# Expert loop: activation transposes confined to one PSUM bank, and the in-loop attention mixing (shares and product buffer) moved from SBUF into the other bank

A Trainium2 kernel in raw Bass, reviewed for correctness before it was run.

## The reference

~~~python
import numpy as np
import jax
import jax.numpy as jnp
def _softmax(x, axis=-1):
    return jax.nn.softmax(x, axis=axis)
def _gelu(x):
    return jax.nn.gelu(x, approximate=True)
def _silu(x):
    return jax.nn.silu(x)
def _sigmoid(x):
    return jax.nn.sigmoid(x)
def _layernorm(x, axis=-1, eps=1e-05):
    m = jnp.mean(x, axis=axis, keepdims=True)
    v = jnp.var(x, axis=axis, keepdims=True)
    return (x - m) / jnp.sqrt(v + eps)
def _scatter_add(tgt, idx, src, axis=0):
    return tgt.at[idx].add(src)
def _segment_sum(src, seg, n):
    return jax.ops.segment_sum(src, seg, n)
kernel_name = 'mk_prb_d1_jaxref_r8_3d9be5'
def setup_inputs(seed: int=0):
    np.random.seed(seed)
    _w = jnp.asarray
    def _L0_attn_setup():
        import jax, jax.numpy as jnp
        import numpy as np
        HEADS = 16
        key = jax.random.key(seed)
        k1, k2, k3, k4 = jax.random.split(key, 4)
        C, T, E = (8, 512, 128)
        D = E // HEADS
        x = jax.random.normal(k1, (C, T, E), dtype=jnp.float32)
        Wq = jax.random.normal(k2, (D, D), dtype=jnp.float32) * (1.0 / np.sqrt(D))
        Wk = jax.random.normal(k3, (D, D), dtype=jnp.float32) * (1.0 / np.sqrt(D))
        Wv = jax.random.normal(k4, (D, D), dtype=jnp.float32) * (1.0 / np.sqrt(D))
        return {'x': x, 'Wq': Wq, 'Wk': Wk, 'Wv': Wv}
    _L0_attn_in = _L0_attn_setup()
    def _L0_ffn_setup():
        import jax, jax.numpy as jnp
        import numpy as np
        DIM = 128
        INTER = 176
        N_EXPERTS = 16
        TOPK = 2
        N_SHARED = 2
        SHARED_INTER = N_SHARED * INTER
        ROUTE_SCALE = 1.0
        key = jax.random.key(seed)
        ks = jax.random.split(key, 16)
        s = 0.02
        return {'x': jax.random.normal(ks[0], (2, 256, DIM), dtype=jnp.float32), 'gate_w': jax.random.normal(ks[1], (DIM, N_EXPERTS), dtype=jnp.float32) * s, 'gate_b': jnp.zeros((N_EXPERTS,), dtype=jnp.float32), 'w1': jax.random.normal(ks[2], (N_EXPERTS, DIM, INTER), dtype=jnp.float32) * s, 'b1': jnp.zeros((N_EXPERTS, INTER), dtype=jnp.float32), 'w3': jax.random.normal(ks[3], (N_EXPERTS, DIM, INTER), dtype=jnp.float32) * s, 'b3': jnp.zeros((N_EXPERTS, INTER), dtype=jnp.float32), 'w2': jax.random.normal(ks[4], (N_EXPERTS, INTER, DIM), dtype=jnp.float32) * s, 'b2': jnp.zeros((N_EXPERTS, DIM), dtype=jnp.float32), 'sw1': jax.random.normal(ks[5], (DIM, SHARED_INTER), dtype=jnp.float32) * s, 'sb1': jax.random.normal(ks[6], (SHARED_INTER,), dtype=jnp.float32) * s, 'sw3': jax.random.normal(ks[7], (DIM, SHARED_INTER), dtype=jnp.float32) * s, 'sb3': jax.random.normal(ks[8], (SHARED_INTER,), dtype=jnp.float32) * s, 'sw2': jax.random.normal(ks[9], (SHARED_INTER, DIM), dtype=jnp.float32) * s, 'sb2': jax.random.normal(ks[10], (DIM,), dtype=jnp.float32) * s}
    _L0_ffn_in = _L0_ffn_setup()
    _d = {'L0_attn_x': _L0_attn_in['x'], 'L0_attn_Wq': _L0_attn_in['Wq'], 'L0_attn_Wk': _L0_attn_in['Wk'], 'L0_attn_Wv': _L0_attn_in['Wv'], 'L0_ffn_gate_w': _L0_ffn_in['gate_w'], 'L0_ffn_gate_b': _L0_ffn_in['gate_b'], 'L0_ffn_w1': _L0_ffn_in['w1'], 'L0_ffn_b1': _L0_ffn_in['b1'], 'L0_ffn_w3': _L0_ffn_in['w3'], 'L0_ffn_b3': _L0_ffn_in['b3'], 'L0_ffn_w2': _L0_ffn_in['w2'], 'L0_ffn_b2': _L0_ffn_in['b2'], 'L0_ffn_sw1': _L0_ffn_in['sw1'], 'L0_ffn_sb1': _L0_ffn_in['sb1'], 'L0_ffn_sw3': _L0_ffn_in['sw3'], 'L0_ffn_sb3': _L0_ffn_in['sb3'], 'L0_ffn_sw2': _L0_ffn_in['sw2'], 'L0_ffn_sb2': _L0_ffn_in['sb2']}
    _x0 = _d['L0_attn_x']
    _d['L0_attn_x'] = jax.random.normal(jax.random.fold_in(jax.random.key(seed), 1), (16, 256, 128), dtype=_x0.dtype)
    del _x0
    return _d
def reference(L0_attn_x, L0_attn_Wq, L0_attn_Wk, L0_attn_Wv, L0_ffn_gate_w, L0_ffn_gate_b, L0_ffn_w1, L0_ffn_b1, L0_ffn_w3, L0_ffn_b3, L0_ffn_w2, L0_ffn_b2, L0_ffn_sw1, L0_ffn_sb1, L0_ffn_sw3, L0_ffn_sb3, L0_ffn_sw2, L0_ffn_sb2):
    def _L0_attn_ref(x, Wq, Wk, Wv):
        import jax, jax.numpy as jnp
        import numpy as np
        HEADS = 16
        C, T, E = x.shape
        H = HEADS
        D = E // H
        xr = x.reshape(C, T, H, D)
        q = jnp.einsum('cthd,ed->cthe', xr, Wq)
        k = jnp.einsum('cthd,ed->cthe', xr, Wk)
        v = jnp.einsum('cthd,ed->cthe', xr, Wv)
        diag_scores = jnp.einsum('cthd,cthd->cth', q, k) / jnp.sqrt(jnp.asarray(E, x.dtype))
        probs = jax.nn.softmax(diag_scores, axis=0)
        vsum = v.sum(axis=1)
        attn = probs[..., None] * vsum[:, None, :, :]
        return attn.reshape(C, T, E)
    def _L0_ffn_ref(x, gate_w, gate_b, w1, b1, w3, b3, w2, b2, sw1, sb1, sw3, sb3, sw2, sb2):
        import jax, jax.numpy as jnp
        import numpy as np
        DIM = 128
        INTER = 176
        N_EXPERTS = 16
        TOPK = 2
        N_SHARED = 2
        SHARED_INTER = N_SHARED * INTER
        ROUTE_SCALE = 1.0
        shape = x.shape
        xf = x.reshape(-1, DIM)
        logits = xf @ gate_w + gate_b
        scores = jax.nn.softmax(logits.astype(jnp.float32), axis=-1)
        top_vals, top_idx = jax.lax.top_k(scores, TOPK)
        weights = (top_vals * ROUTE_SCALE).astype(x.dtype)
        cw = (jax.nn.one_hot(top_idx, N_EXPERTS, dtype=x.dtype) * weights[..., None]).sum(axis=1)
        h = jnp.einsum('td,edh->teh', xf, w1) + b1
        g = jnp.einsum('td,edh->teh', xf, w3) + b3
        a = jax.nn.silu(h) * g
        y = jnp.einsum('teh,ehd,te->td', a, w2, cw) + cw @ b2
        z = jax.nn.silu(xf @ sw1 + sb1) * (xf @ sw3 + sb3) @ sw2 + sb2
        return (y + z).reshape(shape)
    x = L0_attn_x
    xn = _layernorm(x, axis=-1)
    x = x + _L0_attn_ref(xn, L0_attn_Wq, L0_attn_Wk, L0_attn_Wv) + _L0_ffn_ref(xn, L0_ffn_gate_w, L0_ffn_gate_b, L0_ffn_w1, L0_ffn_b1, L0_ffn_w3, L0_ffn_b3, L0_ffn_w2, L0_ffn_b2, L0_ffn_sw1, L0_ffn_sb1, L0_ffn_sw3, L0_ffn_sb3, L0_ffn_sw2, L0_ffn_sb2)
    return x
_drawn_inputs = setup_inputs
def setup_inputs(seed=0):
    import zlib
    import numpy as np
    out = dict(_drawn_inputs(seed))
    spreads = {'L0_ffn_gate_b': (0.0, 0.8),
     'L0_ffn_b1': (0.0, 0.8),
     'L0_ffn_b3': (0.0, 0.8),
     'L0_ffn_b2': (0.0, 0.8)}
    factors = {'L0_ffn_gate_w': 7.468,
     'L0_ffn_w1': 8.0,
     'L0_ffn_w3': 8.0,
     'L0_ffn_w2': 8.0,
     'L0_ffn_sw1': 8.0,
     'L0_ffn_sb1': 8.0,
     'L0_ffn_sw3': 8.0,
     'L0_ffn_sb3': 8.0,
     'L0_ffn_sw2': 8.0,
     'L0_ffn_sb2': 18.143}
    for name, (base, spread) in spreads.items():
        noise = np.random.default_rng([zlib.crc32(name.encode()), seed]).standard_normal(out[name].shape)
        drawn = base * np.exp(spread * noise) if base else spread * noise
        out[name] = jnp.asarray(drawn.astype(out[name].dtype))
    for name, factor in factors.items():
        out[name] = (out[name] * factor).astype(out[name].dtype)
    return out
~~~

## The kernel before

This version passed the check below.

Parts that the change does not touch are left out, as marked.

~~~python
import concourse.bass as bass
from concourse import mybir
from contextlib import ExitStack
ALU = mybir.AluOpType
ACT = mybir.ActivationFunctionType
AX = mybir.AxisListType
F32 = mybir.dt.float32
F32R = mybir.dt.float32r
BF16 = mybir.dt.bfloat16
I32 = mybir.dt.int32
U32 = mybir.dt.uint32
P = 128
C, T = 16, 256
N = C * T
NT = N // P
GT = 4
NG = NT // GT
GW = GT * P
QT = 2 * GT
POOLED = (4, 5)
HT = NT // 2
H, D = 16, 8
NE, F = 16, 176
FH = F // 2
FP = 96
SP3 = 112
F2 = 2 * F
SF = 352
SCH = [(0, 128), (128, 128), (256, 96)]
NB = len(SCH)
NS = (2 * N + NE * (P - 1)) // P
UN = 12
HELD = 4
ROW = P + 16
TOK, CWT = P + 1, P + 2
RS = N // P + 1
ND = NS - 2 * N // P
NSL = NE * RS + ND
NZ = NE + ND
CL, NC = 2, NT // 2
YX = 8
DONE = (HT, HT + 8, HT + 12, HT + 14, NT)
LV = len(DONE) + 1
TAIL = tuple((c, 2) for c in range(0, C - 2, 2)) + ((C - 2, 1), (C - 1, 1))
LOOP_ADDS = (0, 1, 2, 3, 4)
TAIL_PE = 5
TAIL_DVE = (6, 7, 8)
ADD_AT = (58, 59, 61, 62, 64, 65, 67, 68, 70, 71, 73, 74, 76, 77, 79, 80, 81, 81, 82, 82)
COVER = tuple((2 * t * P + NE * (P - 1)) // P for t in DONE)
FETCH = {59: 0, 61: 1, 63: 2, 65: 3, 74: 4, 76: 5}
FINAL = {6: 3, 7: 4, 8: 5}
LOOPED = 60
NW = 11
KEPT = 4
RAW = 8
ATT_AT = tuple(3 + 5 * (n // 2) + 2 * (n % 2) for n in range(16))
ATT_LOOP = 8
WP = P - 1
EARLY = ((2, 3), (5, 6))
EG = 7
G_BANK = (4, 7)
PACE_UP = {0: 4, 1: 5, 4: 6, 14: 8, 18: 9, 20: 10, 23: 11, 25: 12, 27: 13, 42: 16, 43: 17, 48: 18, 49: 19, 54: 20, 56: 21, 58: 22, 59: 23, 62: 24}
PACE_Y = {12: 1, 17: 2, 22: 3, 28: 4, 29: 5, 34: 6, 35: 7, 37: 8}
PACE_W = {21: 1, 24: 2, 26: 3, 31: 4, 40: 5, 44: 6, 50: 7, 53: 8, 57: 9, 60: 10}
PACE_Z = {10: 1, 16: 2, 39: 4, 46: 5, 52: 6}
EPS = 1e-5
BIG = 3.0e38
WQ = NE * F2 // NW
NBIAS = NE * F2
K_ID, K_BLK, K_U, K_ONE = 0, 128, 256, 384
K_REV = 512
K_SLOT = K_REV + NE
K_EOFF = K_SLOT + 1
K_TOK = K_EOFF + NE
K_TOK2 = K_TOK + NT
K_PAD = K_TOK2 + NT
K_FOLD = K_PAD + NZ
K_RND = K_FOLD + P
K_STEP = K_RND + LV * NE
K_GW = K_STEP + LV * NE
K_GB = K_GW + NE
K_SB = K_GB + NE
K_HL = K_SB + 2 * NB
K_FIN = K_HL + NE
K_FINB = K_FIN + UN
KW = K_FINB + UN
WARM = 9
NY = 2 * N + NZ * P
class Chain:
    def __init__(self, eng, sem):
        self.eng, self.sem, self.base, self.n = eng, sem, 0, 0
    def did(self, ins):
        ins.then_inc(self.sem, 1)
        self.n += 1
    def sync(self, ins=None):
        if ins is not None:
            self.did(ins)
        self.eng.wait_ge(self.sem, self.base + self.n)
    def turn(self, start, it, per):
        self.base, self.n = start + it * per, 0
    def after(self, total):
        self.base, self.n = 0, total
def build(nc, d):
    ctx = ExitStack()
    with ctx:
        def sb(name, shape, dt=F32):
            return ctx.enter_context(nc.sbuf_tensor(name, shape, dt))
        def sem(name):
            return ctx.enter_context(nc.semaphore(name))
        xslot = nc.dram_tensor("xslot", (NSL * P, ROW), F32).ap()
        ydram = nc.dram_tensor("ydram", (NY, P), F32).ap()
        vdram = nc.dram_tensor("vdram", (1, C * P), F32).ap()
        bdram = nc.dram_tensor("bdram", (2, NBIAS), F32).ap()
# ... lines 114 to 116 left out
        X = sb("X", [P, NT, P])
        XR = sb("XR", [P, NT, ROW])
# ... lines 119 to 125 left out
        fzb = sb("fzb", [P, NZ * ROW])
        fz = fzb[:]
        xsum = sb("xsum", [P, C])
        wbd = sb("wbd", [P, 3, P])
# ... lines 130 to 146 left out
        sd = sb("sd", [P, C, 2 * H])
        pr = sb("pr", [P, C, 2 * H])
        alt = sb("alt", [P, NT, 2])
        mbf = sb("mbf", [P, 2, NE, HT], BF16)
        cum = sb("cum", [P, 2, NE, HT], BF16)
        gate = sb("gate", [P, 8, NT * NE])
        lg, ex, lg2, m1, m2, eq = (gate[:, k].rearrange("p (t e) -> p t e", e=NE) for k in range(6))
        keep = gate[:, 7, 0:NE * HT].rearrange("p (e t) -> p e t", t=HT)
        Vb = gate[:, 0:4].rearrange("p k w -> p (k w)").rearrange("p (c e) -> p c e", c=C)
        sm = sb("sm", [P, 8, NT])
        se = gate[:, 6, 0:3 * LV * NE].rearrange("p (k w) -> p k w", k=3)
        mxa = sb("mxa", [P, 2 * H])
        ntl = sb("ntl", [P, LV * NE], I32)
        idx = sb("idx", [P, 2, NT], I32)
        ge = gate[0:NS, 5, 0:3 * LV * NE].rearrange("p (k w) -> p k w", k=3)
        sz = sb("sz", [P, LV * NE])
        slf = sb("slf", [NS, 2])
        emi = sb("emi", [2, NS], I32)
        padr = sb("padr", [1, NE], I32)
        fin = sb("fin", [1, len(FINAL) * UN], I32)
        finf = sb("finf", [1, len(FINAL) * UN])
        sS = sb("sS", [P, 2, NB, GW])
        sG = w13l[:].bitcast(F32)[:, 0:2 * NB * GW].rearrange("p (b c w) -> p b c w", b=2, c=NB)
        vS = sb("vS", [C, P])
        def landing(c, w):
            flat, n = (XR[:].rearrange("p t r -> p (t r)"), c) if c < YX else (xnT, c - YX)
            return flat[:, n * 2 * CL * P:(n + w) * 2 * CL * P].rearrange("p (t k e) -> p t k e", k=2, e=P)
        RX = fw[:, 0:UN * ROW].rearrange("p (u r) -> p u r", r=ROW)
        mixed = fz[:, 0:4 * P].rearrange("p (b w) -> p b w", b=2)
        prod_w = prod[:].rearrange("p b w -> p (b w)")
        sg = prod_w[:, 2 * P:2 * P + 2 * F].rearrange("p (b w) -> p b w", b=2)
        ra = prod_w[:, 2 * P + 2 * F:2 * P + 4 * F].rearrange("p (b w) -> p b w", b=2)
        Wk = fw[:, UN * ROW:UN * ROW + (UN + 4) * P]
        yb = Wk[:, 0:UN * P].rearrange("p (u e) -> p u e", e=P)
        raT = Wk[0:FH + 1, UN * P:(UN + 4) * P].rearrange("p (b w) -> p b w", b=2)
        PS = ctx.enter_context(nc.psum_tensor("PS", [P, 8, 512], F32))
        MX, MX2, R1, R2, SUM, CW1, CW2 = range(7)
        ident = kc[:, K_ID:K_ID + P]
        rev_b = kc[:, K_REV:K_REV + NE].rearrange("p (a e) -> p a e", a=1).to_broadcast([P, HT, NE])
        def over_e(col):
            return col.rearrange("p (t a) -> p t a", a=1).to_broadcast([P, HT, NE])
        l_x = [sem(f"l_x{g}") for g in range(NG)]
        l_kc, l_ws, l_sw, l_s2, l_w13, l_w2, l_b = (sem(n) for n in ("l_kc", "l_ws", "l_sw", "l_s2", "l_w13", "l_w2", "l_b"))
        cd, ca, cp = sem("cd"), sem("ca"), sem("cp")
        k_fz, k_bf, k_wbd, k_mbd, k_bh, k_bl, k_keep, k_warm = (sem(n) for n in ("k_fz", "k_bf", "k_wbd", "k_mbd", "k_bh", "k_bl", "k_keep", "k_warm"))
        d_bst, d_bup, d_fill, d_vs, d_vb = (sem(n) for n in ("d_bst", "d_bup", "d_fill", "d_vs", "d_vb"))
        s_var, s_std, s_rs, s_xn, s_xp, s_tp, s_xt = (sem(n) for n in ("s_var", "s_std", "s_rs", "s_xn", "s_xp", "s_tp", "s_xt"))
        s_gl, s_y, s_pr, s_m2 = (sem(n) for n in ("s_gl", "s_y", "s_pr", "s_m2"))
        s_lg, s_dl, s_ds, s_exg, s_exa, s_v, s_vs = (sem(n) for n in ("s_lg", "s_dl", "s_ds", "s_exg", "s_exa", "s_v", "s_vs"))
        s_cum, s_tot, s_rk, s_em, s_idx, s_cw, s_pad, s_sl, s_slt = (
            sem(n) for n in ("s_cum", "s_tot", "s_rk", "s_em", "s_idx", "s_cw", "s_pad", "s_sl", "s_slt"))
        s_up, s_sg, s_si, s_sm, s_z, s_za = (sem(n) for n in ("s_up", "s_sg", "s_si", "s_sm", "s_z", "s_za"))
        s_at, s_ax = sem("s_at"), sem("s_ax")
        r_am, r_ax = sem("r_am"), sem("r_ax")
        k_s1, k_r1 = (sem(n) for n in ("k_s1", "k_r1"))
        d_sc = [[[sem(f"d_sc{k}{h}{q}") for q in range(2)] for h in range(2)] for k in range(2)]
        d_rx = [sem(f"d_rx{u}") for u in range(UN)]
        d_y = [sem(f"d_y{u}") for u in range(UN)]
        r_tp, r_xh, r_xl, r_up, r_sg, r_a, r_at, r_att, r_dn, r_y = (
            sem(n) for n in ("r_tp", "r_xh", "r_xl", "r_up", "r_sg", "r_a", "r_at", "r_att", "r_dn", "r_y"))
        d_yl = [sem(f"d_yl{i}") for i in range(len(TAIL))]
        d_o = sem("d_o")
        r_f, r_fs = sem("r_f"), sem("r_fs")
        s_fin, s_l1, s_l2 = sem("s_fin"), sem("s_l1"), sem("s_l2")
        p_gate = sem("p_gate")
        s_w, s_wh, s_wl = sem("s_w"), sem("s_wh"), sem("s_wl")
        s_f1, s_f2 = sem("s_f1"), sem("s_f2")
        x_v = d["x"].rearrange("(c p b) e -> p c (b e)", p=P, b=CL)
        out_v = d["out"].rearrange("(c p b) e -> p c (b e)", p=P, b=CL)
        y_v = ydram[0:2 * N, :].rearrange("(p t k) e -> p t k e", t=NT, k=2)
        xs_v = xslot.rearrange("(s p) r -> s p r", p=P)
        def steps(run, between={}):
            for j in range(-1, NS + 4):
                if j in between:
                    between[j]()
                run(j)
        def has(j):
# ... lines 224 to 226 left out
        def _(sp):
# ... lines 228 to 234 left out
            sp.dma_start(sw13[:], d["sw13"]).then_inc(l_sw, 16)
            for g in range(4, NG):
                load_x(g)
            sp.dma_start(wbd[:].rearrange("p a b -> p (a b)"), d["wqk"]).then_inc(l_ws, 16)
# ... lines 239 to 241 left out
            sp.wait_ge(k_fz, 2)
            fz_v = fz.rearrange("p (q r) -> p q r", r=ROW)
            sp.dma_start(xs_v[NE * RS:NSL].rearrange("s p r -> p s r"), fz_v[:, NE:NZ, :]).then_inc(d_fill, 16)
            sp.dma_start(w13, d["w13"]).then_inc(l_w13, 16)
            sp.dma_start(w2, d["w2"]).then_inc(l_w2, 16)
# ... lines 247 to 253 left out
            for e in range(NE):
                sp.reg_load(pad, padr[0:1, e:e + 1])
                row = sp.snap(pad, min_val=e * RS * P, max_val=e * RS * P + N)
                sp.dma_start(xslot[bass.ds(row, P), :], fz_v[:, e, :]).then_inc(d_fill, 16)
            sp.wait_ge(d_vs, 16)
            sp.wait_ge(s_idx, 4)
            sp.wait_ge(s_cw, 4)
            sp.dma_start(Vb.rearrange("p c e -> p (c e)"), vdram.to_broadcast([P, C * P])).then_inc(d_vb, 16)
            sp.wait_ge(d_bst, 32)
            sp.wait_ge(d_fill, 16 + 16 * NE)
            sp.dma_start(w13h[WP:P, :].bitcast(F32), bdram[0:1, :]).then_inc(d_bup, 16)
            sp.wait_ge(s_sm, 2 * NB)
# ... lines 266 to 327 left out
        def _(pool):
# ... lines 329 to 332 left out
            pool.memset(keep[:, :, 0:1], 0.0).then_inc(k_keep, 1)
            pool.memset(fz, 0.0).then_inc(k_fz, 1)
            pool.memset(XR[:, :, CWT + 1:ROW], 0.0)
            pool.memset(XR[:, :, P:P + 1], 1.0)
# ... lines 337 to 340 left out
            pool.wait_ge(k_fz, 1)
            pool.tensor_copy(fz.rearrange("p (s r) -> p s r", r=ROW)[:, :, TOK:TOK + 1].bitcast(I32),
                             kc[:, K_PAD:K_PAD + NZ].bitcast(I32).rearrange("p (s a) -> p s a", a=1)).then_inc(k_fz, 1)
            ch.did(pool.tensor_copy(XR[:, :, TOK:TOK + 1].bitcast(I32),
# ... lines 345 to 350 left out
            for g in POOLED:
                pool.wait_ge(s_rs, g // 2 + 1)
                for t in range(g * GT, (g + 1) * GT):
                    ins = pool.tensor_scalar(XR[:, t, 0:P], X[:, t, :], mv[:, t, 0:1], rstd[:, t:t + 1],
                                             ALU.subtract, ALU.mult)
                ins.then_inc(s_xp, 1)
            ch.sync()
            n = 0
# ... lines 359 to 388 left out
        def _(dve):
            ch = Chain(dve, cd)
            def stats(g):
                dve.wait_ge(l_x[g], 16)
                for t in range(g * GT, (g + 1) * GT):
                    ins = dve.bn_stats(st[:, t, :], X[:, t, :])
                ch.sync(ins)
                for t in range(g * GT, (g + 1) * GT):
                    ins = dve.bn_aggr(mv[:, t, :], st[:, t, :])
                ins.then_inc(s_var, 1)
            def invert(q):
                dve.wait_ge(s_std, q + 1)
                v = rstd[:, q * QT:(q + 1) * QT]
                dve.reciprocal(v, v).then_inc(s_rs, 1)
            def norm(g):
                dve.wait_ge(s_rs, g // 2 + 1)
                for t in range(g * GT, (g + 1) * GT):
                    ins = dve.tensor_scalar(XR[:, t, 0:P], X[:, t, :], mv[:, t, 0:1], rstd[:, t:t + 1],
                                            ALU.subtract, ALU.mult)
                ins.then_inc(s_xn, 1)
            def half(h):
                return slice(h * HT, (h + 1) * HT)
            def flat(v, h):
                return v[:, half(h)].rearrange("p t e -> p (t e)")
            def first(h):
                v = half(h)
                at = PS[:, G_BANK[h], 0:HT * NE].rearrange("p (t e) -> p t e", e=NE)
                dve.wait_ge(s_gl, (h + 1) * NG // 2)
                ch.sync(dve.tensor_reduce(sm[:, MX, v], at, AX.X, ALU.max))
                dve.tensor_tensor(lg[:, v], at, over_e(sm[:, MX, v]), ALU.subtract).then_inc(s_dl, 1)
# ... lines 419 to 423 left out
                ch.sync(dve.scalar_tensor_tensor(out=flat(lg2, h), in0=flat(m1, h), scalar=-BIG, in1=flat(lg, h),
                                                 op0=ALU.mult, op1=ALU.add))
            def second(h):
                v = half(h)
# ... lines 428 to 431 left out
            def third(h):
# ... lines 433 to 435 left out
                ch.sync(dve.tensor_tensor(mbf[:, h], m1[:, v].rearrange("p t e -> p e t"),
                                          m2[:, v].rearrange("p t e -> p e t"), ALU.add))
            def weigh(h):
                v = half(h)
                dve.wait_ge(s_exg, 2 * h + 2)
                ch.sync(dve.tensor_reduce(sm[:, SUM, v], ex[:, v], AX.X, ALU.add))
                dve.reciprocal(XR[:, v, CWT:CWT + 1], sm[:, SUM, v].rearrange("p (t a) -> p t a", a=1)).then_inc(s_cw, 1)
                dve.wait_ge(s_cw, 2 * h + 1)
                dve.tensor_tensor(alt[:, v, 1:2], sm[:, CW2, v].rearrange("p (t a) -> p t a", a=1),
                                  XR[:, v, CWT:CWT + 1], ALU.mult).then_inc(s_cw, 1)
            def rank(h):
                dve.wait_ge(k_keep, 1)
                dve.tensor_tensor_scan(cum[:, h].rearrange("p e t -> p (e t)"), keep.rearrange("p e t -> p (e t)"),
                                       mbf[:, h].rearrange("p e t -> p (e t)"), 0.0, ALU.mult, ALU.add).then_inc(s_cum, 1)
            def index(k, h):
                v = half(h)
# ... lines 452 to 488 left out
            def slot_table():
# ... lines 490 to 492 left out
                dve.wait_ge(s_tot, 1)
                dve.tensor_tensor(padr[:], PS[0:1, 4, (LV - 1) * NE:LV * NE], kc[0:1, K_EOFF:K_EOFF + NE], ALU.add).then_inc(s_pad, 1)
                ch.sync(dve.tensor_tensor(ntl[:], PS[:, 4, 0:LV * NE], kc[:, K_RND:K_RND + LV * NE], ALU.add))
                ch.sync(dve.tensor_scalar(ntl[:], ntl[:], 7, None, ALU.arith_shift_right))
                ch.sync(dve.tensor_copy(level, ntl[:]))
                ch.did(dve.tensor_copy(size[:, 0, :], lv[:, 0, :]))
                ch.did(dve.tensor_tensor(size[:, 1:LV, :], lv[:, 1:LV, :], lv[:, 0:LV - 1, :], ALU.subtract))
                ch.sync(dve.tensor_scalar(left, level, -1.0, float(RS), ALU.mult, ALU.add))
                ch.did(dve.tensor_tensor(lf[:, 1:LV, 0:NE - 1], lf[:, 1:LV, 0:NE - 1], lv[:, 0:LV - 1, 1:NE], ALU.add))
                ch.did(dve.scalar_tensor_tensor(out=lf[:, 0:LV - 1, NE - 1], in0=lv[:, 0:LV - 1, 0], scalar=-float(NE * RS),
                                                in1=lf[:, 0:LV - 1, NE - 1], op0=ALU.add, op1=ALU.add))
                ch.sync(dve.tensor_tensor_scan(ends, kc[:, K_ONE:K_ONE + LV * NE], sz[:], 0.0, ALU.mult, ALU.add))
                ch.sync(dve.tensor_tensor(ge[:, 2, :], slot_no.to_broadcast([NS, LV * NE]), ends[0:NS], ALU.is_ge))
                ch.did(dve.tensor_tensor(ge[:, 0, :], ge[:, 2, :], kc[0:NS, K_STEP:K_STEP + LV * NE], ALU.mult))
                ch.sync(dve.tensor_tensor(ge[:, 1, :], ge[:, 2, :], left[0:NS], ALU.mult))
                ch.sync(dve.tensor_reduce(slf[:], ge[:, 0:2, :], AX.X, ALU.add))
                ch.sync(dve.tensor_scalar(slf[:, 0:1], slf[:, 0:1], float(NE - 1), None, ALU.min))
                dve.tensor_tensor(slf[:, 1:2], slf[:, 1:2], slot_no, ALU.add).then_inc(s_sl, 1)
            def final_waits():
                reach = se[0:1, 1, :].rearrange("p (k e) -> p k e", e=NE)[:, LV - len(FINAL):LV, NE - 1:NE].to_broadcast([1, len(FINAL), UN])
                at = kc[0:1, K_FIN:K_FIN + UN].rearrange("p (a j) -> p a j", a=1).to_broadcast([1, len(FINAL), UN])
                base = kc[0:1, K_FINB:K_FINB + UN].rearrange("p (a j) -> p a j", a=1).to_broadcast([1, len(FINAL), UN])
                ch.sync(dve.tensor_tensor(finf[:].rearrange("p (k j) -> p k j", j=UN), reach, at, ALU.is_gt))
                dve.scalar_tensor_tensor(out=fin[:].rearrange("p (k j) -> p k j", j=UN),
                                         in0=finf[:].rearrange("p (k j) -> p k j", j=UN), scalar=16.0, in1=base,
                                         op0=ALU.mult, op1=ALU.add).then_inc(s_fin, 1)
            def slots():
                dve.wait_ge(s_slt, 1)
                dve.tensor_copy(emi[:], PS[0:2, 4, LV * NE:LV * NE + NS]).then_inc(s_em, 1)
            def gated(g, b):
                for c, (_, m) in enumerate(SCH):
                    dve.wait_ge(s_si, g * NB + c + 1)
                    dve.tensor_tensor(sS[0:m, b, c, :], sS[0:m, b, c, :], sG[0:m, b, c, :], ALU.mult).then_inc(s_sm, 1)
            def gated_up(g, c):
                m, k, b = SCH[c][1], (c + g) % 2, g % 2
                dve.wait_ge(s_sg, g * NB + c + 2 * NB + 1)
                dve.scalar_tensor_tensor(out=sS[0:m, b, c, :], in0=PS[0:m, 2 + k, :], scalar=sbc[0:m, c, 1:2],
                                         in1=sS[0:m, b, c, :], op0=ALU.add, op1=ALU.mult).then_inc(s_sm, 1)
            def add_z(g):
                dve.wait_ge(s_z, g + 1)
                v = X[:, g * GT:(g + 1) * GT, :].rearrange("p t e -> p (t e)")
                dve.tensor_tensor(v, PS[:, 5 if g < 2 else 4, :], v, ALU.add).then_inc(s_za, 1)
            def mix(out, c):
                prv = pr[:, c, :].rearrange("p (b h) -> p b h", b=2).rearrange(
                    "p b (h a) -> p b h a", a=1).to_broadcast([P, 2, H, D])
                vbv = Vb[:, c:c + 1, :].rearrange("p a (h e) -> p a h e", h=H).to_broadcast([P, 2, H, D])
                return dve.tensor_tensor(out.rearrange("p (b h e) -> p b h e", b=2, h=H), prv, vbv, ALU.mult)
            def attend(g, z_in):
                for k in range(2):
                    c = g * 2 + k
                    ins = mix(PS[:, 7, k * 2 * P:(k + 1) * 2 * P], c)
                ins.then_inc(s_at, 1)
                dve.wait_ge(s_at, g + 1)
                if z_in:
                    dve.wait_ge(s_za, g + 1)
                v = X[:, g * GT:(g + 1) * GT, :].rearrange("p t e -> p (t e)")
                dve.tensor_tensor(v, PS[:, 7, :], v, ALU.add).then_inc(s_ax, 1)
                dve.wait_ge(s_ax, g + 1)
            def score(g):
                dve.wait_ge(s_y, g + 1)
                if g >= 2:
                    ch.sync()
                dve.tensor_tensor(prod[:, g % 2, :].rearrange("p (t e) -> p t e", t=GT),
                                  PS[:, 6 + g % 2, :].rearrange("p (t e) -> p t e", t=GT),
                                  XR[:, g * GT:(g + 1) * GT, 0:P], ALU.mult).then_inc(s_pr, 1)
            def tally(g):
                dve.wait_ge(s_pr, g + 1)
                ch.did(dve.tensor_reduce(sc[:, g * GT * H:(g + 1) * GT * H],
                                         prod[:, g % 2, :].rearrange("p (r d) -> p r d", d=D), AX.X, ALU.add))
            def split(q):
                dve.wait_ge(s_wh, q + 1)
                cols = slice(q * WQ, (q + 1) * WQ)
                dve.tensor_tensor(w13l[0:WP, cols], PS[0:WP, 5, 0:WQ], w13h[0:WP, cols].bitcast(F32), ALU.subtract).then_inc(s_wl, 1)
            def shift_scores():
# ... lines 567 to 571 left out
            def shares():
                dve.wait_ge(s_exa, 1)
                ch.sync(dve.tensor_reduce(mxa[:], pr[:].rearrange("p c r -> p r c"), AX.X, ALU.add))
                ch.sync(dve.reciprocal(mxa[:], mxa[:]))
                ch.sync(dve.tensor_tensor(pr[:], pr[:],
                                          mxa[:].rearrange("p (a r) -> p a r", a=1).to_broadcast([P, C, 2 * H]), ALU.mult))
                dve.wait_ge(d_vb, 16)
# ... lines 579 to 640 left out
            split(8)
            add_z(5)
            gated_up(7, 0)
            gated_up(7, 1)
            split(9)
            dve.wait_ge(s_w, RAW)
            dve.memset(Wk[64:96, UN * P:(UN + 4) * P], 1.0).then_inc(k_r1, 1)
            gated_up(7, 2)
            split(10)
            def run(j):
                if has(j + 1):
                    b = (j + 1) % 2
                    dve.wait_ge(r_xh, j + 2)
                    dve.tensor_tensor(rxl[:, b, :], PS[:, b, 0:P], rxh[:, b, :].bitcast(F32), ALU.subtract).then_inc(r_xl, 1)
                if has(j):
                    b = j % 2
                    dve.wait_ge(r_sg, j + 1)
                    dve.tensor_tensor(ra[:, b, :], sg[:, b, :], PS[:, 2 + b, F:F2], ALU.mult).then_inc(r_a, 1)
                if has(j - 2):
                    b, v = j % 2, (j - 2) % UN
                    dve.wait_ge(r_dn, j - 1)
                    dve.tensor_scalar(yb[:, v, :], PS[:, 6 + b, 0:P], RX[:, v, CWT:CWT + 1], None, ALU.mult).then_inc(r_y, 1)
            def attend_rows(n):
                c, b, k = ATT_LOOP + n // 2, n // 2 % 2, n % 2
                if n == 0:
                    dve.wait_ge(d_fill, 16 + 16 * NE)
                if k == 0:
                    mix(mixed[:, b, :], c).then_inc(r_am, 1)
                else:
                    dve.wait_ge(r_am, n // 2 + 1)
                    dve.wait_ge(s_za, c // 2 + 1)
                    o = X[:, c * CL:(c + 1) * CL, :].rearrange("p t e -> p (t e)")
                    dve.tensor_tensor(o, mixed[:, b, :], o, ALU.add).then_inc(r_ax, 1)
            def add_rows(n):
                i, b, k = LOOP_ADDS[n // 4], n // 2 % 2, n % 2
                c, w = TAIL[i]
                o = X[:, (c + b) * CL:(c + b + 1) * CL, :]
                rows = landing(c, w)[:, b * CL:(b + 1) * CL, k, :]
                if k:
                    dve.wait_ge(s_l1, n // 2 + 1)
                else:
                    dve.wait_ge(d_yl[i], 16)
                    if n == 0:
                        dve.wait_ge(r_ax, len(ATT_AT) // 2)
                dve.tensor_tensor(o, rows, o, ALU.add).then_inc(s_l2 if k else s_l1, 1)
            for j in range(-1, NS + 4):
                if j == 0:
                    add_z(6)
                if j == 1:
                    add_z(7)
                run(j)
                for n, at in enumerate(ATT_AT):
                    if at == j:
                        attend_rows(n)
                for n, at in enumerate(ADD_AT):
                    if at == j:
                        add_rows(n)
            for n, i in enumerate(TAIL_DVE):
                c, w = TAIL[i]
                o = X[:, c * CL:(c + w) * CL, :]
                dve.wait_ge(d_yl[i], 16)
                dve.tensor_tensor(o, landing(c, w)[:, :, 0, :], o, ALU.add).then_inc(s_f1, 1)
                dve.wait_ge(s_f1, n + 1)
                dve.tensor_tensor(o, o, landing(c, w)[:, :, 1, :], ALU.add).then_inc(s_f2, 1)
        @block.scalar
        def _(act):
            def early(n):
                g, c = n // NB, n % NB
                m = SCH[c][1]
                act.wait_ge(s_up, n + 1)
                act.activation(sS[0:m, g, c, :], PS[0:m, EARLY[n % 2][0], :], ACT.Identity, bias=sbc[0:m, c, 0:1]).then_inc(s_sg, 1)
                act.activation(sG[0:m, g, c, :], PS[0:m, EARLY[n % 2][1], :], ACT.Identity, bias=sbc[0:m, c, 1:2]).then_inc(s_sg, 1)
            def silus(g):
                for c, (_, m) in enumerate(SCH):
# ... lines 715 to 724 left out
            def copies(g):
                act.wait_ge(s_tp, g + 1)
                for k in range(2):
                    act.activation(xnT[:, g * GW + k * T:g * GW + (k + 1) * T], PS[:, g % 2, k * T:(k + 1) * T],
                                   ACT.Copy, accum_out=xsum[:, 2 * g + k:2 * g + k + 1]).then_inc(s_xt, 1)
            def second_exp(h):
                act.wait_ge(s_m2, h + 1)
# ... lines 732 to 737 left out
            def high(q):
                act.wait_ge(s_w, q + 1)
                act.activation(w13h[0:WP, q * WQ:(q + 1) * WQ], PS[0:WP, 5, 0:WQ], ACT.Copy).then_inc(s_wh, 1)
            act.wait_ge(k_warm, 1)
            act.activation(eps[:, 1:2], eps[:, 0:1], ACT.Sqrt)
# ... lines 743 to 760 left out
            act.wait_ge(l_b, 16)
            act.activation(bhi[:], braw[:], ACT.Copy).then_inc(k_bh, 1)
            silus(0)
            copies(6)
            copies(7)
            early(5)
            act.wait_ge(k_mbd, 1)
            act.activation(mbd[:], PS[:, 0, 0:P], ACT.Copy).then_inc(k_mbd, 1)
            act.wait_ge(s_v, 1)
            act.activation(vS[:], PS[0:C, 1, 0:P], ACT.Copy).then_inc(s_vs, 1)
            silus(1)
            shifted_exp(1)
# ... lines 773 to 790 left out
            act.wait_ge(s_ds, 1)
            act.activation(pr[:].rearrange("p c r -> p (c r)"), sd[:].rearrange("p c r -> p (c r)"), ACT.Exp,
                           scale=float(P) ** -0.5).then_inc(s_exa, 1)
            act.wait_ge(s_z, 4)
# ... lines 795 to 800 left out
            high(6)
            high(7)
            gates(6, 1)
            gates(6, 2)
            high(8)
            act.wait_ge(s_z, 6)
            gates(7, 0)
            gates(7, 1)
            high(9)
            gates(7, 2)
            high(10)
            def run(j):
                if has(j + 1):
                    b = (j + 1) % 2
                    act.wait_ge(r_tp, j + 2)
                    act.activation(rxh[:, b, :], PS[:, b, 0:P], ACT.Copy).then_inc(r_xh, 1)
                if has(j):
                    b = j % 2
                    act.wait_ge(r_up, j + 1)
                    act.activation(sg[:, b, :], PS[:, 2 + b, 0:F], ACT.Silu).then_inc(r_sg, 1)
                if has(j - 1):
                    b = (j - 1) % 2
                    act.wait_ge(r_at, j)
                    act.activation(raT[0:FH, b, :], PS[0:FH, 5 - b, 0:2 * P], ACT.Copy).then_inc(r_att, 1)
            act.wait_ge(k_r1, 1)
            steps(run)
            c, w = TAIL[TAIL_PE]
            act.wait_ge(r_f, 1)
            act.activation(X[:, c * CL:(c + w) * CL, :].rearrange("p t e -> p (t e)"), PS[:, 0, :], ACT.Copy).then_inc(r_fs, 1)
            act.wait_ge(r_fs, 1)
            act.dma_start(out_v[:, c:c + w, :],
                          X[:, c * CL:(c + w) * CL, :].rearrange("p (c b) e -> p c (b e)", b=CL)).then_inc(d_o, 16)
            c, w = TAIL[TAIL_DVE[0]]
            act.wait_ge(s_f2, 1)
            act.dma_start(out_v[:, c:c + w, :],
                          X[:, c * CL:(c + w) * CL, :].rearrange("p (c b) e -> p c (b e)", b=CL)).then_inc(d_o, 16)
        @block.tensor
        def _(pe):
            def turn(g):
                if g in POOLED:
                    pe.wait_ge(s_xp, POOLED.index(g) + 1)
                else:
                    pe.wait_ge(s_xn, g + 1 - sum(o < g for o in POOLED))
                if g >= 2:
                    pe.wait_ge(s_xt, 2 * g - 2)
                for t in range(GT):
                    ins = pe.transpose(PS[:, g % 2, t * P:(t + 1) * P], XR[:, g * GT + t, 0:P], ident)
                ins.then_inc(s_tp, 1)
            def bias(h):
                pe.matmul(PS[:, G_BANK[h], 0:HT * NE].rearrange("p (t e) -> p t e", e=NE), kc[0:1, K_ONE:K_ONE + P],
                          gb.rearrange("p (a e) -> p a e", a=1).to_broadcast([1, HT, NE]), start=True, stop=False)
            def logits(g):
                pe.wait_ge(s_xt, 2 * g + 2)
                for t in range(g * GT, (g + 1) * GT):
                    k = t % HT
                    ins = pe.matmul(PS[:, G_BANK[t // HT], k * NE:(k + 1) * NE], xnT[:, t * P:(t + 1) * P], gw, start=False, stop=(k == HT - 1))
                ins.then_inc(s_gl, 1)
            def rank(h):
                at = PS[:, 4, h * HT * NE:(h + 1) * HT * NE].rearrange("p (e t) -> p e t", e=NE)
# ... lines 860 to 866 left out
            def project(g):
                if g >= 2:
                    pe.wait_ge(s_pr, g - 1)
                for t in range(GT):
                    tile = g * GT + t
                    ins = pe.matmul(PS[:, 6 + g % 2, t * P:(t + 1) * P], xnT[:, tile * P:(tile + 1) * P], mbd[:],
                                    start=True, stop=True)
                ins.then_inc(s_y, 1)
            def up(g, c):
                f, m = SCH[c]
# ... lines 877 to 884 left out
            def fold(q):
                if q:
                    pe.wait_ge(s_wl, q)
                else:
                    pe.wait_ge(l_w13, 16)
                    pe.wait_ge(s_za, 2)
                pe.matmul(PS[:, 5, 0:WQ], kc[:, K_FOLD:K_FOLD + P], w13[:, q * WQ:(q + 1) * WQ],
                          start=True, stop=True).then_inc(s_w, 1)
# ... lines 893 to 899 left out
            def down(g):
# ... lines 901 to 904 left out
                elif g:
                    pe.wait_ge(s_za, g)
                for t in range(GT):
                    zt = PS[:, 5 if g < 2 else 4, t * P:(t + 1) * P]
                    for c, (_, m) in enumerate(SCH):
                        k = m + (c == NB - 1)
                        ins = pe.matmul(zt, sS[0:k, b, c, t * P:(t + 1) * P], sw2[0:k, c, :], start=(c == 0), stop=(c == NB - 1))
                ins.then_inc(s_z, 1)
            pe.wait_ge(k_warm, 2)
            for _ in range(WARM):
# ... lines 915 to 942 left out
            pe.wait_ge(k_wbd, 1)
            pe.wait_ge(s_xt, 2 * NG)
            pe.matmul(PS[:, 0, 0:P], wbd[:, 0, :], wbd[:, 1, :], start=True, stop=True).then_inc(k_mbd, 1)
            pe.matmul(PS[0:C, 1, 0:P], xsum[:], wbd[:, 2, :], start=True, stop=True).then_inc(s_v, 1)
# ... lines 947 to 963 left out
            for k in range(LV):
                at = PS[:, 4, k * NE:(k + 1) * NE]
                ins = pe.matmul(at, obf[:], cum[:, 0, :, HT - 1], start=True, stop=(k < 2))
                if k >= 2:
                    ins = pe.matmul(at, obf[:], cum[:, 1, :, DONE[k - 1] - HT - 1], start=False, stop=True)
            ins.then_inc(s_tot, 1)
            project(2)
            up(3, 1)
# ... lines 972 to 976 left out
            pe.wait_ge(s_sl, 1)
            pe.matmul(PS[0:2, 4, LV * NE:LV * NE + NS], slf[:], ident[0:NS, 0:NS], start=True, stop=True).then_inc(s_slt, 1)
            project(4)
            up(4, 1)
# ... lines 981 to 1004 left out
            fold(10)
            pe.wait_ge(s_sm, NG * NB - 1)
            held = [pe.alloc_register(f"expert{v}") for v in range(HELD)]
            def read_expert(j, u):
# ... lines 1009 to 1012 left out
            def run(j):
                if has(j + 1):
                    b, v = (j + 1) % 2, (j + 1) % UN
                    if j == 0:
                        pe.wait_ge(s_sm, NG * NB)
                    pe.wait_ge(d_rx[v], 16 * ((j + 1) // UN + 1))
                    pe.transpose(PS[:, b, 0:P], RX[:, v, 1:P + 1], ident).then_inc(r_tp, 1)
                if has(j):
                    b = j % 2
                    e = expert(j)
                    if j == 0:
                        pe.wait_ge(s_wl, NW)
                        pe.wait_ge(d_bup, 32)
                        pe.wait_ge(l_w2, 16)
                    pe.wait_ge(r_xl, j + 1)
                    for k, (x, w) in enumerate(((rxh, w13h), (rxl, w13h), (rxh, w13l))):
                        ins = pe.matmul(PS[:, 2 + b, 0:F2], x[:, b, :], w[:, bass.ds(e * F2, F2)], start=(k == 0), stop=(k == 2))
                    ins.then_inc(r_up, 1)
                    if has(j + 1):
                        read_expert(j + 1, j + 1)
                if has(j - 1):
                    b = (j - 1) % 2
                    pe.wait_ge(r_a, j)
                    if j == 2:
                        pe.wait_ge(s_za, NG)
                    pe.transpose(PS[0:FH, 5 - b, 0:P], ra[:, b, 0:FH], ident)
                    pe.transpose(PS[0:FH, 5 - b, P:2 * P], ra[:, b, FH:F], ident).then_inc(r_at, 1)
                if has(j - 2):
                    b = j % 2
                    e = expert(j - 2)
                    if j == 2:
                        pe.wait_ge(s_ax, ATT_LOOP // 2)
                    pe.wait_ge(r_att, j - 1)
                    if not has(j - 1):
                        pe.wait_ge(r_y, j - 3)
                    for k in range(2):
                        n = FH + 1 - k
                        ins = pe.matmul(PS[:, 6 + b, 0:P], raT[0:n, b, k * P:(k + 1) * P],
                                        w2[0:n, bass.ds(e * 2 * P + k * P, P)], start=(k == 0), stop=(k == 1))
                    ins.then_inc(r_dn, 1)
            read_expert(0, 0)
            steps(run, {0: lambda: down(6), 1: lambda: down(7)})
            pe.wait_ge(r_xl, NS)
            c, w = TAIL[TAIL_PE]
            pe.wait_ge(d_yl[TAIL_PE], 16)
            pe.wait_ge(r_ax, len(ATT_AT) // 2)
            at = PS[:, 0, :].rearrange("p (t e) -> p t e", e=P)
            pe.matmul(at, ident, X[:, c * CL:(c + w) * CL, :], start=True, stop=False)
            pe.matmul(at, ident, landing(c, w)[:, :, 0, :], start=False, stop=False)
            pe.matmul(at, ident, landing(c, w)[:, :, 1, :], start=False, stop=True).then_inc(r_f, 1)
def constants():
    import numpy as np
    k = np.zeros((P, KW), np.float32)
    i, j = np.arange(P)[:, None], np.arange(P)[None, :]
    k[:, K_ID:K_ID + P] = i == j
    k[:, K_BLK:K_BLK + P] = i // D == j // D
    k[:, K_U:K_U + P] = -1.0 * (i >= j)
    k[:, K_ONE:K_ONE + P] = 1
# ... lines 1071 to 1088 left out
def arrays_of(inp):
# ... lines 1090 to 1094 left out
    w2 = np.zeros((FP, NE, 2, P), np.float32)
    w2[0:FH] = a[f + "w2"].reshape(NE, 2, FH, P).transpose(2, 0, 1, 3)
    w2[FH, :, 0] = a[f + "b2"]
    kc = constants()
    kc[:, K_GW:K_GW + NE] = a[f + "gate_w"]
# ... lines 1100 to 1107 left out
    r = {
        "x": a["L0_attn_x"].reshape(N, P),
        "kc": kc,
        "wqk": np.concatenate([np.tile(a["L0_attn_Wq"], (H, H)), np.tile(a["L0_attn_Wk"], (H, H)),
                               np.tile(a["L0_attn_Wv"].T, (H, H))], axis=1),
# ... lines 1113 to 1118 left out
def program(nc, arrays):
    d = {n: nc.dram_tensor(f"in_{n}", v.shape, mybir.dt.from_np(v.dtype), kind="ExternalInput").ap()
         for n, v in arrays.items()}
    d["out"] = nc.dram_tensor("out_0", (N, P), F32, kind="ExternalOutput").ap()
# ... lines 1123 to 1132 left out
~~~

## The change

The expert loop used PSUM banks 5 and 4 alternately for the transposed activations. The new version keeps those transposes in bank 5 alone, with the tensor engine waiting for the scalar engine's copy of one slot before it transposes the next. Bank 4 then holds the softmax shares of chunks 8 to 15 and one product buffer, so the attention rows added inside the loop read and write PSUM instead of the zero-fill buffer in SBUF. The vector engine therefore no longer waits for the fill DMAs before it starts those rows.

~~~diff
--- before.py
+++ after.py
@@ -171,9 +171,8 @@
         def landing(c, w):
             flat, n = (XR[:].rearrange("p t r -> p (t r)"), c) if c < YX else (xnT, c - YX)
             return flat[:, n * 2 * CL * P:(n + w) * 2 * CL * P].rearrange("p (t k e) -> p t k e", k=2, e=P)
         RX = fw[:, 0:UN * ROW].rearrange("p (u r) -> p u r", r=ROW)
-        mixed = fz[:, 0:4 * P].rearrange("p (b w) -> p b w", b=2)
         prod_w = prod[:].rearrange("p b w -> p (b w)")
         sg = prod_w[:, 2 * P:2 * P + 2 * F].rearrange("p (b w) -> p b w", b=2)
         ra = prod_w[:, 2 * P + 2 * F:2 * P + 4 * F].rearrange("p (b w) -> p b w", b=2)
         Wk = fw[:, UN * ROW:UN * ROW + (UN + 4) * P]
@@ -196,9 +195,9 @@
         s_cum, s_tot, s_rk, s_em, s_idx, s_cw, s_pad, s_sl, s_slt = (
             sem(n) for n in ("s_cum", "s_tot", "s_rk", "s_em", "s_idx", "s_cw", "s_pad", "s_sl", "s_slt"))
         s_up, s_sg, s_si, s_sm, s_z, s_za = (sem(n) for n in ("s_up", "s_sg", "s_si", "s_sm", "s_z", "s_za"))
         s_at, s_ax = sem("s_at"), sem("s_ax")
-        r_am, r_ax = sem("r_am"), sem("r_ax")
+        r_sh, r_am, r_ax = sem("r_sh"), sem("r_am"), sem("r_ax")
         k_s1, k_r1 = (sem(n) for n in ("k_s1", "k_r1"))
         d_sc = [[[sem(f"d_sc{k}{h}{q}") for q in range(2)] for h in range(2)] for k in range(2)]
         d_rx = [sem(f"d_rx{u}") for u in range(UN)]
         d_y = [sem(f"d_y{u}") for u in range(UN)]
@@ -531,17 +530,17 @@
             def add_z(g):
                 dve.wait_ge(s_z, g + 1)
                 v = X[:, g * GT:(g + 1) * GT, :].rearrange("p t e -> p (t e)")
                 dve.tensor_tensor(v, PS[:, 5 if g < 2 else 4, :], v, ALU.add).then_inc(s_za, 1)
-            def mix(out, c):
-                prv = pr[:, c, :].rearrange("p (b h) -> p b h", b=2).rearrange(
+            def mix(out, share, c):
+                prv = share.rearrange("p (b h) -> p b h", b=2).rearrange(
                     "p b (h a) -> p b h a", a=1).to_broadcast([P, 2, H, D])
                 vbv = Vb[:, c:c + 1, :].rearrange("p a (h e) -> p a h e", h=H).to_broadcast([P, 2, H, D])
                 return dve.tensor_tensor(out.rearrange("p (b h e) -> p b h e", b=2, h=H), prv, vbv, ALU.mult)
             def attend(g, z_in):
                 for k in range(2):
                     c = g * 2 + k
-                    ins = mix(PS[:, 7, k * 2 * P:(k + 1) * 2 * P], c)
+                    ins = mix(PS[:, 7, k * 2 * P:(k + 1) * 2 * P], pr[:, c, :], c)
                 ins.then_inc(s_at, 1)
                 dve.wait_ge(s_at, g + 1)
                 if z_in:
                     dve.wait_ge(s_za, g + 1)
@@ -660,18 +659,19 @@
                     b, v = j % 2, (j - 2) % UN
                     dve.wait_ge(r_dn, j - 1)
                     dve.tensor_scalar(yb[:, v, :], PS[:, 6 + b, 0:P], RX[:, v, CWT:CWT + 1], None, ALU.mult).then_inc(r_y, 1)
             def attend_rows(n):
-                c, b, k = ATT_LOOP + n // 2, n // 2 % 2, n % 2
+                c, k = ATT_LOOP + n // 2, n % 2
+                mixed = PS[:, 4, 2 * P:4 * P]
                 if n == 0:
-                    dve.wait_ge(d_fill, 16 + 16 * NE)
+                    dve.wait_ge(r_sh, 1)
                 if k == 0:
-                    mix(mixed[:, b, :], c).then_inc(r_am, 1)
+                    mix(mixed, PS[:, 4, n * H:n * H + 2 * H], c).then_inc(r_am, 1)
                 else:
                     dve.wait_ge(r_am, n // 2 + 1)
                     dve.wait_ge(s_za, c // 2 + 1)
                     o = X[:, c * CL:(c + 1) * CL, :].rearrange("p t e -> p (t e)")
-                    dve.tensor_tensor(o, mixed[:, b, :], o, ALU.add).then_inc(r_ax, 1)
+                    dve.tensor_tensor(o, mixed, o, ALU.add).then_inc(r_ax, 1)
             def add_rows(n):
                 i, b, k = LOOP_ADDS[n // 4], n // 2 % 2, n % 2
                 c, w = TAIL[i]
                 o = X[:, (c + b) * CL:(c + b + 1) * CL, :]
@@ -687,8 +687,11 @@
                 if j == 0:
                     add_z(6)
                 if j == 1:
                     add_z(7)
+                if j == 2:
+                    dve.wait_ge(s_za, NG)
+                    dve.tensor_copy(PS[:, 4, 0:2 * P], pr[:, ATT_LOOP:C, :].rearrange("p c r -> p (c r)")).then_inc(r_sh, 1)
                 run(j)
                 for n, at in enumerate(ATT_AT):
                     if at == j:
                         attend_rows(n)
@@ -820,9 +823,9 @@
                     act.activation(sg[:, b, :], PS[:, 2 + b, 0:F], ACT.Silu).then_inc(r_sg, 1)
                 if has(j - 1):
                     b = (j - 1) % 2
                     act.wait_ge(r_at, j)
-                    act.activation(raT[0:FH, b, :], PS[0:FH, 5 - b, 0:2 * P], ACT.Copy).then_inc(r_att, 1)
+                    act.activation(raT[0:FH, b, :], PS[0:FH, 5, 0:2 * P], ACT.Copy).then_inc(r_att, 1)
             act.wait_ge(k_r1, 1)
             steps(run)
             c, w = TAIL[TAIL_PE]
             act.wait_ge(r_f, 1)
@@ -1032,19 +1035,19 @@
                         read_expert(j + 1, j + 1)
                 if has(j - 1):
                     b = (j - 1) % 2
                     pe.wait_ge(r_a, j)
-                    if j == 2:
-                        pe.wait_ge(s_za, NG)
-                    pe.transpose(PS[0:FH, 5 - b, 0:P], ra[:, b, 0:FH], ident)
-                    pe.transpose(PS[0:FH, 5 - b, P:2 * P], ra[:, b, FH:F], ident).then_inc(r_at, 1)
+                    if j >= 2:
+                        pe.wait_ge(r_att, j - 1)
+                    pe.transpose(PS[0:FH, 5, 0:P], ra[:, b, 0:FH], ident)
+                    pe.transpose(PS[0:FH, 5, P:2 * P], ra[:, b, FH:F], ident).then_inc(r_at, 1)
                 if has(j - 2):
                     b = j % 2
                     e = expert(j - 2)
                     if j == 2:
                         pe.wait_ge(s_ax, ATT_LOOP // 2)
-                    pe.wait_ge(r_att, j - 1)
                     if not has(j - 1):
+                        pe.wait_ge(r_att, j - 1)
                         pe.wait_ge(r_y, j - 3)
                     for k in range(2):
                         n = FH + 1 - k
                         ins = pe.matmul(PS[:, 6 + b, 0:P], raT[0:n, b, k * P:(k + 1) * P],
~~~

## The check

The check is the build for the chip, then a run in the instruction-level simulator with its race detector on. The run must end, and the outputs must be finite and agree with the reference within bounds. The ways it can end:

A. it passes
B. a data race: two accesses to the same memory (SBUF, PSUM or DRAM) that nothing orders, a PSUM bank conflict among them
C. a semaphore race: a wait that different increments can meet, or an increment or clear that is not ordered with a wait and can change what the wait sees
D. deadlock or hang: instructions wait on each other for ever, whether the build finds the cycle, the simulator stops, or the run times out
E. NaN or inf turns up in an output or on the way
F. wrong values: finite, but they differ from the reference by more than the check allows
G. a read of memory that was never written or still holds another tile's data, or an access out of bounds
H. the build refuses the kernel: no space, an operand or instruction that the hardware rules do not allow, or a check of the builder such as low-precision accumulation
I. the chip stops the program with an error

## The review, before the run

**Bank 5, PE against ACT.** Each slot's transposes now land in `PS[0:FH, 5, ...]`, so slot j-1 overwrites slot j-2.
- At step j the PE runs `pe.wait_ge(r_att, j - 1)` before the transposes. ACT increments `r_att` once per slot, so slots 0..j-2 have been copied out.
- At j = 1 nothing in the loop precedes. The last earlier readers are `high(10)` and `split(10)`, closed by `pe.wait_ge(s_wl, NW)` at j = 0; `split` itself waits on `s_wh`.
- ACT's copy also reads bank 5 and waits `r_at >= j`.

**The moved `r_att` wait.** The down matmul of slot j-2 needs `r_att >= j-1`. While `has(j - 1)` holds, the wait before the transposes supplies it in the same step. NS is 79, so the only step with `has(j - 2)` and not `has(j - 1)` is j = 80, and that branch waits `r_att >= 79` itself. `raT[b]` is rewritten for slot j-1 only after `r_at >= j`; the down matmul of slot j-3 is earlier on the PE. Banks 6/7 keep their order through `r_a`, or through `r_y` at the end.

**Deadlock.** ACT's copy of slot j-2 sits in ACT step j-1. It needs `r_tp >= j+1`, `r_up >= j` and `r_at >= j-1`, all produced in PE step j-1. No cycle arises.

**Bank 4 ownership.** `down(6)` and `down(7)` write it on the PE before steps 0 and 1, and `add_z(6)` and `add_z(7)` read it on DVE. The new copy follows `dve.wait_ge(s_za, NG)`, with NG = 8. `add_z(7)` has waited `s_z >= 8`, so the PE's last write is finished. In the loop the PE uses banks 0/1, 2/3, 5 and 6/7, and ACT uses 0/1, 2/3 and 5. Dropping the PE's `s_za` wait is therefore harmless. The tail matmul is in bank 0, and its X operand is ordered by `r_ax >= 8`.

**Shares.** The copy writes 8 × 32 = 256 columns. For even n, chunk 8 + n/2 starts at (n/2)·32 = n·H; n = 14 gives 224..255. The first read waits `r_sh >= 1`. `pr` is complete before the loop. Columns 256..511 of `mixed` do not overlap the shares.

**Single `mixed` buffer: the least trusted place.** It was double-buffered, and now the product for n+1 overwrites what the add at odd n reads, with no direct wait on `r_ax`. `ATT_AT` gives 3, 5, 8, 10, 13, ..., so the add at j = 5 is followed by the next write at j = 8.
- DVE step 6 issues the `rxl` for slot 7, raising `r_xl` to 8, after that add.
- PE step 7 waits `r_xl >= 8` and raises `r_up` to 8.
- ACT step 7 raises `r_sg` to 8, and DVE step 7 waits for it.

The add has therefore completed before step 8, given in-order DVE completion. The passing code already relies on that: `stats` increments only on the last of four `bn_stats`. The gap is three steps for every pair. The product-to-add read is covered by `r_am >= n // 2 + 1`, with one increment per even n.

**Operand rules.** `mix` takes one PSUM input and one SBUF input (`Vb`), and the add takes PSUM `mixed` and SBUF X. The Trainium skill's PSUM page allows VectorE one PSUM tensor input and 4-byte PSUM writes; both hold. Reading and writing bank 4 within one DVE instruction involves no second engine.

**Removed `d_fill` wait.** It protected `fz`, still the source of the fill DMAs; DVE no longer writes `fz`. SP keeps its own `d_fill` wait.

**Shapes, initialisation, numerics.** The rearrangements match those in `attend`. All 128 partitions of both regions are written before they are read. Copying fp32 shares is exact and the products are unchanged. One more semaphore makes about 134 of the 256 on the core, of which some are reserved.

Chances: A 0.89, B 0.05, C 0.01, D 0.01, E 0.005, F 0.015, G 0.005, H 0.01, I 0.005.

Forecast: A

## The result

The version passed the check. It also gave the right result on a Trainium2 chip.

## An earlier try

An earlier version of this change failed with a data race:

~~~text
PsumBankConflict: PSUM bank conflict (core 0): PE WRITE(PS) and the earlier DVE WRITE(PS) both use PSUM bank 0, partitions 0-31, and nothing orders them: the earlier instruction is DVE instruction #233 and engine PE is only synchronized with DVE instructions through #232. Two engines may not access one 2048-byte PSUM bank within the same 32-partition quadrant at the same time, reads included and whether or not their bytes overlap (here partitions 0-127 on DVE and 0-127 on PE): the bank is one single-ported RAM per partition and the hardware does not arbitrate. On trn2 the NEFF runs to completion and NRT reports TRAINIUM_NC_ERROR_TYPE_PSUM_COLLISION (NRT_EXEC_COMPLETED_WITH_ERR, code 1004), a colliding read can return corrupted data and a colliding Activation or DVE write is mostly dropped; measured for every pairing of a PE write, an Activation read or write and a DVE read or write in one block, clean across quadrants and across banks. Order the two with a semaphore wait, or put them on different banks. (neuron-cc's scheduler fences such pairs, in a pass concourse does not run; Tile serializes the accesses to each PSUM bank.)
[cut]
~~~

From that version to this one:

~~~diff
--- before.py
+++ after.py
@@ -654,24 +654,24 @@
                 if has(j):
                     b = j % 2
                     dve.wait_ge(r_sg, j + 1)
                     dve.tensor_tensor(ra[:, b, :], sg[:, b, :], PS[:, 2 + b, F:F2], ALU.mult).then_inc(r_a, 1)
                 if has(j - 2):
                     b, v = j % 2, (j - 2) % UN
                     dve.wait_ge(r_dn, j - 1)
                     dve.tensor_scalar(yb[:, v, :], PS[:, 6 + b, 0:P], RX[:, v, CWT:CWT + 1], None, ALU.mult).then_inc(r_y, 1)
             def attend_rows(n):
-                c, b, k = ATT_LOOP + n // 2, n // 2 % 2, n % 2
-                mixed = PS[:, 6 + b, P:3 * P]
+                c, k = ATT_LOOP + n // 2, n % 2
+                mixed = PS[:, 4, 2 * P:4 * P]
                 if n == 0:
                     dve.wait_ge(r_sh, 1)
                 if k == 0:
-                    mix(mixed, PS[:, 0, P + n * H:P + n * H + 2 * H], c).then_inc(r_am, 1)
+                    mix(mixed, PS[:, 4, n * H:n * H + 2 * H], c).then_inc(r_am, 1)
                 else:
                     dve.wait_ge(r_am, n // 2 + 1)
                     dve.wait_ge(s_za, c // 2 + 1)
                     o = X[:, c * CL:(c + 1) * CL, :].rearrange("p t e -> p (t e)")
                     dve.tensor_tensor(o, mixed, o, ALU.add).then_inc(r_ax, 1)
             def add_rows(n):
                 i, b, k = LOOP_ADDS[n // 4], n // 2 % 2, n % 2
                 c, w = TAIL[i]
                 o = X[:, (c + b) * CL:(c + b + 1) * CL, :]
@@ -680,21 +680,23 @@
                     dve.wait_ge(s_l1, n // 2 + 1)
                 else:
                     dve.wait_ge(d_yl[i], 16)
                     if n == 0:
                         dve.wait_ge(r_ax, len(ATT_AT) // 2)
                 dve.tensor_tensor(o, rows, o, ALU.add).then_inc(s_l2 if k else s_l1, 1)
             for j in range(-1, NS + 4):
                 if j == 0:
                     add_z(6)
-                    dve.tensor_copy(PS[:, 0, P:3 * P], pr[:, ATT_LOOP:C, :].rearrange("p c r -> p (c r)")).then_inc(r_sh, 1)
                 if j == 1:
                     add_z(7)
+                if j == 2:
+                    dve.wait_ge(s_za, NG)
+                    dve.tensor_copy(PS[:, 4, 0:2 * P], pr[:, ATT_LOOP:C, :].rearrange("p c r -> p (c r)")).then_inc(r_sh, 1)
                 run(j)
                 for n, at in enumerate(ATT_AT):
                     if at == j:
                         attend_rows(n)
                 for n, at in enumerate(ADD_AT):
                     if at == j:
                         add_rows(n)
             for n, i in enumerate(TAIL_DVE):
                 c, w = TAIL[i]
@@ -816,19 +818,19 @@
                     act.wait_ge(r_tp, j + 2)
                     act.activation(rxh[:, b, :], PS[:, b, 0:P], ACT.Copy).then_inc(r_xh, 1)
                 if has(j):
                     b = j % 2
                     act.wait_ge(r_up, j + 1)
                     act.activation(sg[:, b, :], PS[:, 2 + b, 0:F], ACT.Silu).then_inc(r_sg, 1)
                 if has(j - 1):
                     b = (j - 1) % 2
                     act.wait_ge(r_at, j)
-                    act.activation(raT[0:FH, b, :], PS[0:FH, 5 - b, 0:2 * P], ACT.Copy).then_inc(r_att, 1)
+                    act.activation(raT[0:FH, b, :], PS[0:FH, 5, 0:2 * P], ACT.Copy).then_inc(r_att, 1)
             act.wait_ge(k_r1, 1)
             steps(run)
             c, w = TAIL[TAIL_PE]
             act.wait_ge(r_f, 1)
             act.activation(X[:, c * CL:(c + w) * CL, :].rearrange("p t e -> p (t e)"), PS[:, 0, :], ACT.Copy).then_inc(r_fs, 1)
             act.wait_ge(r_fs, 1)
             act.dma_start(out_v[:, c:c + w, :],
                           X[:, c * CL:(c + w) * CL, :].rearrange("p (c b) e -> p c (b e)", b=CL)).then_inc(d_o, 16)
             c, w = TAIL[TAIL_DVE[0]]
@@ -1028,29 +1030,29 @@
                     pe.wait_ge(r_xl, j + 1)
                     for k, (x, w) in enumerate(((rxh, w13h), (rxl, w13h), (rxh, w13l))):
                         ins = pe.matmul(PS[:, 2 + b, 0:F2], x[:, b, :], w[:, bass.ds(e * F2, F2)], start=(k == 0), stop=(k == 2))
                     ins.then_inc(r_up, 1)
                     if has(j + 1):
                         read_expert(j + 1, j + 1)
                 if has(j - 1):
                     b = (j - 1) % 2
                     pe.wait_ge(r_a, j)
-                    if j == 2:
-                        pe.wait_ge(s_za, NG)
-                    pe.transpose(PS[0:FH, 5 - b, 0:P], ra[:, b, 0:FH], ident)
-                    pe.transpose(PS[0:FH, 5 - b, P:2 * P], ra[:, b, FH:F], ident).then_inc(r_at, 1)
+                    if j >= 2:
+                        pe.wait_ge(r_att, j - 1)
+                    pe.transpose(PS[0:FH, 5, 0:P], ra[:, b, 0:FH], ident)
+                    pe.transpose(PS[0:FH, 5, P:2 * P], ra[:, b, FH:F], ident).then_inc(r_at, 1)
                 if has(j - 2):
                     b = j % 2
                     e = expert(j - 2)
                     if j == 2:
                         pe.wait_ge(s_ax, ATT_LOOP // 2)
-                    pe.wait_ge(r_att, j - 1)
                     if not has(j - 1):
+                        pe.wait_ge(r_att, j - 1)
                         pe.wait_ge(r_y, j - 3)
                     for k in range(2):
                         n = FH + 1 - k
                         ins = pe.matmul(PS[:, 6 + b, 0:P], raT[0:n, b, k * P:(k + 1) * P],
                                         w2[0:n, bass.ds(e * 2 * P + k * P, P)], start=(k == 0), stop=(k == 1))
                     ins.then_inc(r_dn, 1)
             read_expert(0, 0)
             steps(run, {0: lambda: down(6), 1: lambda: down(7)})
             pe.wait_ge(r_xl, NS)
~~~

## Which parts matter

Each of these was run through the same check:

- the change without its part at lines 1036 to 1047 (from `if j == 2:`) of the kernel before: failed with a data race ("PsumBankConflict: PSUM bank conflict (core 0): PE WRITE(PS) and the earlier DVE WRITE(PS) both use PSUM bank 4, partitions 0-31, and nothing orders them: the earlier instruction is DVE instruction #238 and engine PE is only synchronized with DVE instructions through #237. Two engines may not access one 2048-byte PSUM bank within the same 32-partition quadrant at the same time, reads included and whether or not their bytes overlap (here partitions 0-127 on DVE and 0-87 on PE): the bank is one single-ported RAM per partition and the hardware does not arbit")

## Why

The change holds because it gives each PSUM bank in the loop a clear set of users. Bank 5 keeps PE and ACT, with a handshake. Bank 4 keeps only DVE once `add_z(7)` has read it.

**Bank 4.** `down(6)` and `down(7)` are its last PE writes, and they stand before loop steps 0 and 1. `add_z(7)` waits `s_z` for 8 before it reads. The copy of the shares stands behind `dve.wait_ge(s_za, NG)`, so it follows that read. After that, `run` on PE names banks 0 to 3, 5, 6 and 7, and ACT names 0 to 3 and 5. No other engine meets DVE in bank 4.

The run without the PE part supports this. The old PE code at j = 2 has b = 1, so `5 - b` is bank 4 and the write covers partitions 0-87. PE has then waited `r_a` for 2. That is the product for slot 1 in `run(1)`, the DVE instruction just before the copy. The report fits: synchronized through #237, conflict with #238. The old `pe.wait_ge(s_za, NG)` only covered `add_z(7)`, which was enough while DVE did nothing more in that bank.

**The earlier try.** It put the shares in bank 0, right behind `add_z(6)`. Bank 0 takes a PE transpose in every second step. The DVE numbers agree. If `add_z(6)` is #232, that copy is #233. In the present order, two instructions of `run(0)`, `add_z(7)` and two of `run(1)` come between, which makes the copy #238. The PE write is then most likely the transpose of slot 2 in step 1. By then PE had waited `r_xl` for 1 and, by the visible part of `down`, `s_za` for 7. Different columns did not help. That try also placed `mixed` in banks 6 and 7, where PE writes the down products. The report stops at bank 0, so whether that failed too is not shown.

**Bank 5.** With one bank, slot j-1's transposes overwrite what ACT copies for slot j-2. `pe.wait_ge(r_att, j - 1)` now stands before the transposes, and ACT raises `r_att` once per slot. Left in its old place after them, the wait would let PE write while ACT reads (not run). The down matmul still has the wait in the same step. At j = 80, where no slot j-1 exists, `if not has(j - 1)` supplies it. The first trip, j = 1, is covered by `pe.wait_ge(s_wl, NW)` at j = 0, after the last `high` and `split`.

**The single product buffer.** `mixed` was two buffers and is now one. The product at an even n overwrites what the add at n - 1 read, with no direct wait on `r_ax`. `ATT_AT` puts that add at j = 5 and the next product at j = 8. Between them DVE raises `r_xl` to 8 in step 6. PE then raises `r_up` to 8, ACT raises `r_sg` to 8, and DVE waits for it in step 7. Every pair has the same gap of three steps.

**Values.** The copy fills 256 columns of fp32. The chunk at even n reads 32 of them from n·H, at most up to column 255. `mixed` begins at 256. PE needs no wait on `r_sh`, since it does not touch bank 4 after `down(7)`; DVE, which alone reads the shares, waits `r_sh` itself.

The evidence does not settle whether the checker needs the relay behind `mixed` or accepts DVE order alone. It also does not show whether the change saves time.

## On a chip

The version gave the right result on a Trainium2 chip, so the main question is answered for that run. The Trainium skill's page on PSUM says that the hardware does not arbitrate two engines in one bank and quadrant, and the simulator's report agrees; by the code, only DVE uses bank 4 after `add_z(7)`, so the use of bank 4 does not rest on lucky timing. How much margin the indirect ordering of `mixed` has on silicon is not shown separately.

## The review in hindsight

The forecast was right. The deciding step was the list of banks per engine: "In the loop the PE uses banks 0/1, 2/3, 5 and 6/7, and ACT uses 0/1, 2/3 and 5." It makes the removed `s_za` wait harmless, and the run without the PE part confirms it from the other side, with a conflict in bank 4.

The `r_att` count, with j = 80 worked out, closed bank 5. The relay for `mixed` was traced with numbers; its dependence on DVE completing in order was stated openly, and no run above isolates it. One small gap: "`pr` is complete before the loop" was asserted without a line. `shares` ends its product into `pr` with `ch.sync`, which would have closed it.

## What to carry to other kernels

When data moves from SBUF into spare PSUM columns, list every engine that touches that bank in the same phase, on every trip. Free columns are not enough: the Trainium skill's page on PSUM makes bank and quadrant the unit of conflict, and in the earlier try the shares lay in columns of bank 0 that PE's transposes in the loop do not write. In the run without the PE part the columns overlapped as well. An old wait that guarded the bank covers only the instructions up to the one that signals it, so a new access added after that instruction needs its own ordering or a bank of its own. When two alternating banks become one, check that the wait for the reader stands before the next write, down to the last trips.
